# A change to a kernel

A Trainium2 kernel in raw Bass. Each change is traced through the code before it is run; then its result is given, and at the end why.

## The inputs

From the reference program:

~~~python
kernel_name = 'mk_cond_seq_d1_seqx_r2_598c37'
~~~

The reference program's inputs, by name, type and shape:

~~~text
x: float32 [64, 128, 512]
itok_B_34_63: int32 [64]
fside_Bx16xSxS_0: float32 [64, 16, 128, 128]
mask_Bx1xSxS_bk0: bool [64, 1, 128, 128]
L0_cond_W_ada: float32 [512, 1024]
L0_cond_b_ada: float32 [1024]
L0_cond_Wq: float32 [512, 512]
L0_cond_bq: float32 [512]
L0_cond_Wk: float32 [512, 512]
L0_cond_bk: float32 [512]
L0_cond_Wv: float32 [512, 512]
L0_cond_bv: float32 [512]
L0_cond_Wo: float32 [512, 512]
L0_cond_bo: float32 [512]
L0_cond_W1: float32 [512, 2048]
L0_cond_b1: float32 [2048]
L0_cond_W2: float32 [2048, 512]
L0_cond_b2: float32 [512]
L0_cond_g2: float32 [512]
L0_cond_beta2: float32 [512]
~~~

## The kernel

This version passes the check below. Parts that the changes do not touch are left out, as marked.

~~~python
import math
from collections import namedtuple
from contextlib import ExitStack
import numpy as np
import concourse.bass as bass
from concourse import mybir
F32 = mybir.dt.float32
F32R = mybir.dt.float32r
I32 = mybir.dt.int32
U8 = mybir.dt.uint8
ACT = mybir.ActivationFunctionType
ALU = mybir.AluOpType
P = 128
# ... lines 14 to 21 left out
DMA = 16
def at_least(eng, sem, count):
    if isinstance(count, int) and count <= 0:
        return
    eng.wait_ge(sem, count)
def variance(dve, st, part, mean, ve, stats_ok, done, var_ready, n, rows):
    even, odd, half = st[:, :, 0:3], st[:, :, 3:6], rows // 2
    at_least(dve, *stats_ok)
    dve.tensor_tensor(part[:, 0, :], even[:, :, 1], odd[:, :, 1], ALU.subtract)
    dve.tensor_tensor(part[:, 1, :], even[:, :, 2], odd[:, :, 2], ALU.add)
    dve.tensor_tensor(part[:, 2, :], even[:, :, 1], odd[:, :, 1], ALU.add).then_inc(done, 1)
    at_least(dve, done, n * 3 + 1)
    dve.tensor_tensor(part[:, 3, :], part[:, 0, :], part[:, 0, :], ALU.mult)
    dve.tensor_scalar(mean, part[:, 2, :], 0.5, None, ALU.mult).then_inc(done, 1)
    at_least(dve, done, n * 3 + 2)
    dve.scalar_tensor_tensor(out=part[:, 0, :], in0=part[:, 3, :], scalar=half / 2.0, in1=part[:, 1, :],
                             op0=ALU.mult, op1=ALU.add).then_inc(done, 1)
    at_least(dve, done, n * 3 + 3)
    dve.tensor_scalar(ve, part[:, 0, :], 1.0 / rows, EPS, ALU.mult, ALU.add).then_inc(var_ready, 1)
# ... lines 41 to 44 left out
class FirstNorm:
    def __init__(self, nc, ctx, hold, x, ident, psX):
        sb = lambda name, shape, dt=F32: ctx.enter_context(nc.sbuf_tensor(name, shape, dt))
        sem = lambda name: hold.enter_context(nc.semaphore(name))
        B, _, DM = x.shape
        self.DM, self.CH, self.ident, self.psX = DM, DM // P, ident, psX
        self.rows = x.rearrange("b s n -> s b n")
        self.xin, self.xn = sb("xin", [P, 2, 2, DM]), sb("xn", [P, 2, DM])
        self.xres, self.adab = sb("xres", [P, 4, 2, DM]), sb("adab", [P, 2, 2 * DM])
        self.st, self.part = sb("st", [P, 2, 6]), sb("part", [P, 4, 2])
        self.mean, self.ve, self.rstd, self.expo = sb("mean", [P, 2]), sb("ve", [P, 2]), sb("rstd", [P, 2]), sb("expo", [P, 2])
        self.xT = [[sb(f"xT{u}_{n}", [P, self.CH, 2 * P], F32R) for n in ("hi", "lo")] for u in range(2)]
        self.x_in = [sem(f"x_in{u}") for u in range(2)]
        self.bn_done, self.part_done, self.var_ready, self.rstd_ready, self.xn_ready = (
            sem("bn_done"), sem("part_done"), sem("var_ready"), sem("rstd_ready"), sem("xn_ready"))
        self.adab_in = [sem(f"adab_in{b}") for b in range(2)]
        self.res_half, self.res_ready = sem("res_half"), sem("res_ready")
        self.xt_done, self.x_hi, self.x_split = sem("xt_done"), sem("x_hi"), sem("x_split")
        self.w_low = {n: sem(f"w{n}_low") for n in "vkq"}
        self.offsets_ready = sem("offsets_ready")
    def load(self, sp, q, u):
# ... lines 66 to 72 stand in the diff
        for b in range(2):
            dve.bn_stats(self.st[:, b, :], self.xin[:, u, b, :]).then_inc(self.bn_done, 1)
    def spread(self, dve, q):
        at_least(dve, self.xn_ready, q * 2)
        at_least(dve, self.rstd_ready, q)
        variance(dve, self.st, self.part, self.mean[:, :], self.ve[:, :], (self.bn_done, q * 2 + 2),
                 self.part_done, self.var_ready, q, self.DM)
# ... lines 80 to 82 left out
    def normalize(self, dve, q, u, b):
        at_least(dve, self.rstd_ready, q + 1)
        at_least(dve, self.res_half, q * 2 + (b - 1))
        dve.tensor_scalar(self.xn[:, b, :], self.xin[:, u, b, :], self.mean[:, b:b + 1], self.rstd[:, b:b + 1],
                          ALU.subtract, ALU.mult).then_inc(self.xn_ready, 1)
# ... lines 88 to 97 stand in the diff
        for c in range(self.CH):
            last = pe.transpose(self.psX[:, c, :], self.xres[:, slot, b, c * P:(c + 1) * P], self.ident[:, :])
        last.then_inc(self.xt_done, 1)
    def high(self, act, q, u, b):
        at_least(act, self.xt_done, q * 2 + (b + 1))
        act.activation(self.xT[u][0][:, :, b * P:(b + 1) * P], self.psX[:, :, :], ACT.Copy).then_inc(self.x_hi, 1)
    def low(self, dve, q, u, b):
        at = slice(b * P, (b + 1) * P)
        at_least(dve, self.x_hi, q * 2 + (b + 1))
        dve.tensor_tensor(self.xT[u][1][:, :, at], self.psX[:, :, :], self.xT[u][0][:, :, at].bitcast(F32),
                          ALU.subtract).then_inc(self.x_split, 1)
A_TYPE = ((4, 0, ALU.add, 3), (5, 4, ALU.subtract, 1), (6, 1, ALU.subtract, 0), (7, 2, ALU.subtract, 5))
# ... lines 110 to 114 left out
        to, a, op, b = kind[m]
# ... lines 116 to 126 left out
class SecondNorm:
    def __init__(self, nc, ctx, hold, resid, ident, psX, NB, FF, r0, r, hTf, T):
        sb = lambda name, shape, dt=F32: ctx.enter_context(nc.sbuf_tensor(name, shape, dt))
        sem = lambda name: hold.enter_context(nc.semaphore(name))
        DM = resid.shape[2]
        self.DM, self.CH, self.NB, self.ident, self.psX = DM, DM // P, NB, ident, psX
        self.rows = resid.rearrange("b s n -> s b n")
        self.r0, self.r, self.hTf, self.T = r0, r, hTf, T
        self.st, self.part, self.mean, self.ve = sb("st2", [P, NB, 6]), sb("part2", [P, 4, NB]), sb("mean2", [P, NB]), sb("ve2", [P, NB])
        self.rstd, self.expo, self.g2_c, self.be_c = sb("rstd2", [P, NB]), sb("expo2", [P, NB]), sb("g2_c", [P, self.CH]), sb("be_c", [P, self.CH])
        self.b1_c = sb("b1_c", [P, FF // P])
# ... lines 138 to 145 left out
    def load(self, sp, n):
        if not isinstance(n, int) or n > 1:
            at_least(sp, self.xt_done, n * 4)
        sp.dma_start(self.of(n)[:, :, :], self.rows[:, bass.ds(n * self.NB, self.NB), :]).then_inc(self.r_in, DMA)
    def statistics(self, dve, n, b):
        at_least(dve, self.r_in, (n + 1) * DMA)
        dve.bn_stats(self.st[:, b, :], self.of(n)[:, b, :]).then_inc(self.bn_done, 1)
    def spread(self, dve, n):
        at_least(dve, self.hn_ready, n * self.NB)
        at_least(dve, self.rstd_ready, n)
        variance(dve, self.st, self.part, self.mean[:, :], self.ve[:, :], (self.bn_done, n * self.NB + self.NB),
                 self.part_done, self.var_ready, n, self.DM)
# ... lines 158 to 161 left out
    def normalize(self, dve, n, b):
        at_least(dve, self.rstd_ready, n + 1)
        dve.tensor_scalar(self.of(n)[:, b, :], self.of(n)[:, b, :], self.mean[:, b:b + 1], self.rstd[:, b:b + 1],
                          ALU.subtract, ALU.mult).then_inc(self.hn_ready, 1)
# ... lines 166 to 171 left out
    def transpose(self, pe, n, e, half):
        at_least(pe, self.hn_ready, n * self.NB + (2 * half + 2))
        at_least(pe, self.xt_copied, e * 2 + half if self.early(n) else 4 + max(0, e * 2 + half - 1) if isinstance(n, int) and n == 1 else n * 4 + (e * 2 + half - 1))
        for kb in range(2):
            for i in range(2):
                c = e + 2 * kb
                last = pe.transpose(self.bank(n, half)[:, kb * 2 + i, :], self.of(n)[:, 2 * half + i, c * P:(c + 1) * P], self.ident[:, :])
        last.then_inc(self.xt_done, 1)
# ... lines 180 to 183 left out
        for kb, to in enumerate(((1, 2), (0, 3))[half]):
# ... lines 185 to 191 left out
    def high(self, act, n, u, e, piece):
        at_least(act, self.xt_copied, n * 4 + (e * 2 + 2))
        if piece:
            at_least(act, self.t_sums, n * 2 + (e + 1))
        ops = (RAW, COMBINED)[piece]
        act.activation(self.T[u][:, 0, ops, e, :], self.turned(n, e)[:, ops.start + 1:ops.stop + 1, :], ACT.Copy).then_inc(self.t_hi, 1)
    def low(self, dve, n, u, e, piece):
        at_least(dve, self.t_hi, (n * 2 + e) * 2 + (piece + 1))
        ops = (RAW, COMBINED)[piece]
        dve.tensor_tensor(self.T[u][:, 1, ops, e, :], self.turned(n, e)[:, ops.start + 1:ops.stop + 1, :],
                          self.T[u][:, 0, ops, e, :].bitcast(F32), ALU.subtract).then_inc(self.t_ready, 1)
class Weights:
    AT = (3, 4, 5, 6, 7, 1, 0, 2)
    def __init__(self, nc, hold, d, raw, wc, units):
        sem = lambda name: hold.enter_context(nc.semaphore(name))
# ... lines 207 to 215 left out
    def load(self, sp, m):
        if m in (6, 7):
            sp.wait_ge(self.w_ready, 2 * ((1, 4)[m - 6] + 1))
        elif m >= self.units + 2:
            sp.wait_ge(self.w_ready, 2 * (m - 1))
        t, done = self.raw[self.place(m)][0], self.raw_in[self.place(m)]
        if m < self.units:
            for q, (a, b) in enumerate(((1, 0), (0, 0), (0, 1), (1, 1))):
                sp.dma_start(t[:, q, :].rearrange("p (c f) -> p c f", c=2), self.rows1[:, b, a, m, :, :]).then_inc(done, DMA)
        else:
            j = m - self.units
            sp.dma_start(t[:, 0, :], self.rows2[0, j, :, 1, :]).then_inc(done, DMA)
            sp.dma_start(t[:, 1, :], self.rows2[0, j, :, 0, :]).then_inc(done, DMA)
            sp.dma_start(t[:, 2:4, :], self.rows2[1, j, :, :, :]).then_inc(done, DMA)
# ... lines 230 to 235 left out
    def high(self, act, m, piece):
        at_least(act, self.raw_in[self.place(m)], self.arrived(m))
        if piece:
            at_least(act, self.w_sums, m + 1)
        act.activation(self.wc[:, self.AT[m % self.units], 0, (RAW, COMBINED)[piece], :], self.of(m, piece), ACT.Copy).then_inc(self.w_hi, 1)
    def low(self, dve, m, piece):
        at_least(dve, self.w_hi, 2 * m + piece + 1)
# ... lines 243 to 249 stand in the diff
    ident = norm.ident
    with ExitStack() as ctx:
        sb = lambda name, shape, dt=F32: ctx.enter_context(nc.sbuf_tensor(name, shape, dt))
        sem = lambda name: hold.enter_context(nc.semaphore(name))
        names = "vkq"
        bo_row, bo_col, bo_rep = sb("bo_row", [B, DM]), sb("bo_col", [P, CH]), sb("bo_rep", [P, CH, P])
        pick, share = sb("pick", [P, 4, P]), sb("share", [P, 2, CH])
        psB = [ctx.enter_context(nc.psum_tensor(f"psB{i}", [P, DM], F32)) for i in range(2)]
        shift_ok, bo_ok, shares_done, share_used = sem("shift_ok"), sem("bo_ok"), sem("shares_done"), sem("share_used")
        raw = [sb(f"raw_{n}", [P, CH, DM]) for n in names]
        split_w = [w["qkvo".index(n)] for n in names]
        w_ada = sb("w_ada", [P, CH, 2 * DM])
        b_ada = sb("b_ada", [B, 2 * DM])
        bq_raw = sb("bq_raw", [P, CH])
        t_int = sb("t_int", [P, 1], I32)
        col = sb("col", [P, 8])
        quarter = sb("quarter", [P, 2])
        q_hi = sb("q_hi", [P, 1], F32R)
        freqs, angle, turns, rest = (sb(n, [P, HALF]) for n in ("freqs", "angle", "turns", "rest"))
        emb, expm, gate = (sb(n, [P, HALF]) for n in ("emb", "expm", "gate"))
# ... lines 270 to 276 stand in the diff
            sem("quarter_ok"), sem("rest_ok"), sem("chain"), sem("gate_turned"), sem("embT_ok"), sem("ada_done"),
            sem("ada_ok"), sem("rows_out"), sem("w_hi"))
        def by_slot(t, c):
# ... lines 280 to 282 left out
        def low(eng, i, chunks):
            eng.wait_ge(w_hi, i + 1)
            for c in chunks:
                if names[i] == "v":
                    last = eng.tensor_tensor(split_w[i][1][:, c, :], raw[i][:, c, :], split_w[i][0][:, c, :].bitcast(F32), ALU.subtract)
                else:
                    last = eng.tensor_tensor(in_slots(split_w[i][1], c), by_slot(raw[i], c),
                                             in_slots(split_w[i][0], c).bitcast(F32), ALU.subtract)
            last.then_inc(norm.w_low[names[i]], 1)
        @block.sync
        def _(sp):
            for half in (slice(0, B), slice(B, 2 * B)):
                sp.dma_start(t_int[half, :], d["t"].rearrange("(b a) -> b a", a=1)).then_inc(small_in, DMA)
            sp.dma_start(freqs[:, :], d["freqs"].rearrange("(a f) -> a f", a=1).to_broadcast([P, HALF])).then_inc(small_in, DMA)
            norm.load(sp, 0, 0)
            sp.dma_start(w_ada[:, :, :], d["W_ada"].rearrange("(c p) n -> p c n", p=P)).then_inc(ada_in, DMA)
            with nc.allow_non_contiguous_dma(reason="bias columns"):
                for t, name in ((bq_raw, "bq"), (bk_c, "bk")):
# ... lines 301 to 303 left out
            for i, n in enumerate(names):
                sp.dma_start(raw[i][:, :, :], d["W" + n].rearrange("(c p) n -> p c n", p=P)).then_inc(w_in[i], DMA)
                if i == 0:
# ... lines 307 to 319 stand in the diff
                for c, unit in enumerate((1.0, TWO_PI)):
                    pool.memset(quarter[a * B:(a + 1) * B, c:c + 1], 0.25 * unit * a).then_inc(quarter_ok, 1)
            pool.wait_ge(quarter_ok, 4)
            pool.memset(norm.expo[:, :], -0.5).then_inc(quarter_ok, 1)
            pool.memset(ident[:, :], 0.0).then_inc(ident_ok, 1)
# ... lines 325 to 335 stand in the diff
            def high(i):
                act.wait_ge(w_in[i], DMA)
                if names[i] == "v":
                    act.activation(split_w[i][0][:, :, :], raw[i][:, :, :], ACT.Copy).then_inc(w_hi, 1)
                    return
                for c in range(CH):
                    last = act.activation(in_slots(split_w[i][0], c), by_slot(raw[i], c), ACT.Copy)
                last.then_inc(w_hi, 1)
            act.wait_ge(rest_ok, 1)
            act.activation(emb[:, :], rest[:, :], ACT.Sin).then_inc(sin_ok, 1)
            act.wait_ge(sin_ok, 1)
# ... lines 347 to 352 stand in the diff
            pe.wait_ge(gate_ok, 1)
            for c in range(CH // 2):
                last = pe.transpose(psT[:, c, :], gate[:, c * P:(c + 1) * P], ident[:, :])
            last.then_inc(gate_turned, 1)
            pe.wait_ge(embT_ok, 1)
# ... lines 358 to 374 stand in the diff
            def then(ins):
                count[0] += 1
                ins.then_inc(chain, 1)
# ... lines 378 to 380 left out
            then(dve.tensor_scalar(col[:, 1:2], col[:, 0:1], 1.0 / NUM_STEPS, None, ALU.mult))
            then(dve.tensor_copy(q_hi[:, :], col[:, 1:2]))
            then(dve.tensor_tensor(col[:, 2:3], col[:, 1:2], q_hi[:, :].bitcast(F32), ALU.subtract))
            then(dve.scalar_tensor_tensor(out=col[:, 3:4], in0=q_hi[:, :].bitcast(F32), scalar=-NUM_STEPS,
                                          in1=col[:, 0:1], op0=ALU.mult, op1=ALU.add))
            then(dve.scalar_tensor_tensor(out=col[:, 4:5], in0=col[:, 2:3], scalar=-NUM_STEPS,
                                          in1=col[:, 3:4], op0=ALU.mult, op1=ALU.add))
            then(dve.scalar_tensor_tensor(out=col[:, 5:6], in0=col[:, 4:5], scalar=1.0 / NUM_STEPS,
                                          in1=col[:, 1:2], op0=ALU.mult, op1=ALU.add))
            then(dve.tensor_scalar(col[:, 6:7], col[:, 5:6], RESCALE, None, ALU.mult))
            then(dve.tensor_scalar(angle[:, :], freqs[:, :], col[:, 6:7], None, ALU.mult))
            k, r = turns[:, :], rest[:, :]
            dve.wait_ge(quarter_ok, 5)
            then(dve.tensor_scalar(k, angle[:, :], 1.0 / TWO_PI, quarter[:, 0:1], ALU.mult, ALU.add))
            then(dve.tensor_scalar(k, k, ROUND, None, ALU.add))
            then(dve.tensor_scalar(k, k, ROUND, None, ALU.subtract))
            then(dve.scalar_tensor_tensor(out=r, in0=k, scalar=-PI_A, in1=angle[:, :], op0=ALU.mult, op1=ALU.add))
            then(dve.scalar_tensor_tensor(out=r, in0=k, scalar=-PI_B, in1=r, op0=ALU.mult, op1=ALU.add))
            then(dve.scalar_tensor_tensor(out=r, in0=k, scalar=-PI_C, in1=r, op0=ALU.mult, op1=ALU.add))
            then(dve.tensor_scalar(r, r, quarter[:, 1:2], None, ALU.add))
            dve.tensor_scalar(r, r, 3.1415925, -3.1415925, ALU.min, ALU.max).then_inc(rest_ok, 1)
            norm.statistics(dve, 0, 0)
            norm.spread(dve, 0)
            dve.wait_ge(exp_ok, 1)
            then(dve.tensor_scalar(expm[:, :], expm[:, :], 1.0, None, ALU.add))
            then(dve.reciprocal(expm[:, :], expm[:, :]))
            dve.tensor_tensor(gate[:, :], emb[:, :], expm[:, :], ALU.mult).then_inc(gate_ok, 1)
            norm.normalize(dve, 0, 0, 0)
            dve.wait_ge(gate_turned, 1)
            dve.tensor_copy(embT[:, :, :, :], psT[:, :, :].rearrange("p c (a b) -> p a c b", a=2)).then_inc(embT_ok, 1)
# ... lines 411 to 432 stand in the diff
Half = namedtuple("Half", "attn prev done mask bias proj value turn gains stats load norm tail last split_o first_o begin end")
def half(p, b, pairs):
    t, batches = p * 2 + b, pairs * 2
    batch, pair = (lambda m: 0 <= m < batches), (lambda q: 0 <= q < pairs)
    return Half(attn=batch(t), prev=batch(t - 1), done=batch(t - 2), mask=batch(t + 1), bias=batch(t + 2), proj=pair(p + 1),
                value=0 if p == pairs - 1 else 2 if pair(p + 1) and p != pairs - 2 else None,
                turn=pair(p + 2), gains=pair(p + 3), stats=b == 0 and pair(p + 3), load=b == 0 and pair(p + 4), norm=batch(t + 5),
                tail=p == pairs - 1, last=t == batches, split_o=t == -1, first_o=t == 1, begin=t if t < 0 else None, end=t - batches if p >= pairs - 4 else None)
def steady(b):
    return Half(attn=True, prev=True, done=True, mask=True, bias=True, proj=True, value=2, turn=True, gains=True, stats=b == 0, load=b == 0,
                norm=True, tail=False, last=False, split_o=False, first_o=False, begin=None, end=None)
def attention_part(nc, block, hold, d, w, norm, ada_rows, resid, psD, bq_s, bk_c, bv_bc, raw_o, wo_in, second, weights):
    B, S, DM = d["x"].shape
    H = d["bias"].shape[1]
    HD, CH = DM // H, DM // P
    HG = P // HD
    G = H // HG
    PAIRS, UNROLL = B // 2, 4
    wq, wk, wv, wo = w
    with ExitStack() as ctx:
        sb = lambda name, shape, dt=F32: ctx.enter_context(nc.sbuf_tensor(name, shape, dt))
        sem = lambda name: hold.enter_context(nc.semaphore(name))
        kf, qf = sb("kf", [P, 2, G, 2 * P]), sb("qf", [P, 2, G, 2 * P])
        v = sb("v", [P, 2, 2, DM])
        bias = sb("bias", [P, 2, H, S])
        mask = sb("mask", [P, 2, S], U8)
        mneg = sb("mneg", [P, 2, S])
        s = sb("s", [P, 2, H, S])
        nmx, sums, rinv = sb("nmx", [P, 2, H]), sb("sums", [P, 2, H]), sb("rinv", [P, 2, H])
        pT = sb("pT", [P, H, P])
        cT = [sb(f"cT_{n}", [P, G, P], F32R) for n in ("hi", "lo")]
        rout = sb("rout", [P, 2, DM])
        psS = [ctx.enter_context(nc.psum_tensor(f"psS{i}", [P, HG, S], F32)) for i in range(G)]
        psC = ctx.enter_context(nc.psum_tensor("psC", [P, G, P], F32))
# ... lines 467 to 476 left out
        ident = norm.ident
# ... lines 478 to 492 left out
        def normalize_p(eng, t, b, g, done=prob_ready):
            heads = slice(HG * g, HG * g + HG)
            at_least(eng, rinv_ready, t * G + (g + 1))
            eng.tensor_tensor(s[:, b, heads, :], s[:, b, heads, :],
                               rinv[:, b, heads].unsqueeze(2).to_broadcast([P, HG, S]), ALU.mult).then_inc(done, 1)
        @block.sync
        def _(sp):
# ... lines 500 to 507 left out
            def load_first_group():
# ... lines 509 to 511 left out
                second.load(sp, 0)
                with nc.allow_non_contiguous_dma(reason="columns of gains and offsets"):
                    for t, name in ((second.g2_c, "g2"), (second.be_c, "beta2"), (second.b1_c, "b1")):
                        sp.dma_start(t[:, :], d[name].rearrange("(c p) -> p c", p=P)).then_inc(second.cols_in, DMA)
            def step(p, u, b, on):
                t = p * 2 + b
                if on.done:
                    store(t - 2, b)
                if on.bias:
                    load_bias(t + 2, p + 1, b)
                if on.load:
                    norm.load(sp, p + 4, u % 2)
                if on.gains:
                    norm.load_gains(sp, ada_rows, p + 3, b)
                if on.end == -8:
                    load_first_group()
                if on.end == -7:
                    weights.load(sp, 0)
                if on.end == -2:
                    sp.wait_ge(second.xt_done, 4)
                    weights.load(sp, 1)
                    sp.wait_ge(q_done, PAIRS * G)
                    second.load(sp, 1)
                if on.end == 0:
                    for m in (2, 3):
                        sp.wait_ge(second.t_ready, 2 * (m - 1))
                        weights.load(sp, m)
                if on.end == 1:
                    for m in (4, 5):
                        weights.load(sp, m)
            run(sp, step)
        @block.gpsimd
        def _(pool):
            def add_mask(q, b, g):
                at_least(pool, bias_in[b], (q + 1) * (2 * DMA))
                at_least(pool, neg_ready[b], q + 1)
                heads = slice(HG * g, HG * g + HG)
                pool.tensor_tensor(bias[:, b, heads, :], bias[:, b, heads, :],
# ... lines 550 to 556 stand in the diff
                if on.end in (-2, -1):
                    second.sums(pool, 0, on.end + 2)
                if on.mask:
                    for g in range(G - 1):
# ... lines 561 to 567 left out
                if on.stats:
# ... lines 569 to 581 left out
        @block.scalar
        def _(act):
            def copy_k(q, u, a):
                at_least(act, k_done, q * G + (a + 1))
                at_least(act, qk_done, (q - 1) * 2)
                act.activation(kf[:, u, a, :], psD[1 - a % 2][:, 0:2 * P], ACT.Identity, bias=bk_c[:, a:a + 1]).then_inc(k_copied, 1)
            def copy_q(q, u, a):
                at_least(act, q_done, q * G + (a + 1))
                act.activation(qf[:, u, a, :], psD[1 - a % 2][:, 0:2 * P], ACT.Identity, bias=bq_s[:, a:a + 1],
# ... lines 591 to 601 left out
            def step(p, u, b, on):
# ... lines 603 to 606 left out
                if on.end in (-2, -1):
                    act.wait_ge(q_done, PAIRS * G)
                    second.high(act, 0, 0, 0, on.end + 2)
# ... lines 610 to 625 left out
                if on.end == -3:
                    second.copy(act, 0, 1, 0)
                if on.attn:
# ... lines 629 to 635 stand in the diff
                if on.split_o:
                    act.wait_ge(wo_in, DMA)
                    act.activation(wo[0][:, :, :], raw_o[:, :, :], ACT.Copy).then_inc(wo_hi, 1)
# ... lines 639 to 643 left out
                if on.end == 0:
                    act.wait_ge(v_done, B)
                    for piece in range(2):
                        second.high(act, 0, 0, 1, piece)
                        weights.high(act, 0, piece)
            act.wait_ge(norm.offsets_ready, 1)
            run(act, step)
        @block.vector
        def _(dve):
            def add_bv(m, u, b):
                at_least(dve, v_done, m + 1)
                at_least(dve, pv_done, m - 3)
                dve.tensor_tensor(v[:, u, b, :], psD[1][:, :], bv_bc[:, :], ALU.add).then_inc(v_ready, 1)
            def scores(t, p, b, g):
# ... lines 658 to 661 left out
                dve.tensor_tensor(s[:, b, heads, :], psS[g][:, :, :], bias[:, b, heads, :], ALU.add).then_inc(score_ready, 1)
# ... lines 663 to 671 left out
            def negate_mask(q, b):
                at_least(dve, mask_in[b], (q + 1) * DMA)
                at_least(dve, bias_ready[b], q * G)
                dve.tensor_scalar(mneg[:, b, :], mask[:, b, :], LOWEST, None, ALU.mult).then_inc(neg_ready[b], 1)
# ... lines 676 to 679 left out
            def add_residual(t, q, slot, b):
                at_least(dve, o_done, t + 1)
                at_least(dve, r_out[b], q * DMA)
                dve.tensor_tensor(rout[:, b, :], psD[0][:, :], norm.xres[:, slot, b, :], ALU.add).then_inc(r_ready, 1)
            def first_half(p, u, b, on):
                t = p * 2 + b
                if on.tail:
# ... lines 687 to 697 left out
                    if b:
                        dve.wait_ge(v_done, B)
                    second.low(dve, 0, 0, 0, b)
                elif on.last:
# ... lines 702 to 704 left out
                    for m in range(second.NB):
                        second.statistics(dve, 1, m)
# ... lines 707 to 722 left out
                            highest(t, b, g)
            def second_half(p, u, b, on):
                t = p * 2 + b
# ... lines 726 to 738 stand in the diff
                if on.attn:
# ... lines 740 to 746 stand in the diff
                if on.value == 2:
                    add_bv(t + 2, (u + 1) % 2, b)
                if on.value == 0:
# ... lines 750 to 752 left out
                if on.end == -7:
                    for m in range(second.NB):
                        second.statistics(dve, 0, m)
                    second.spread(dve, 0)
                if on.end in (-6, -5):
                    for m in range(2):
                        second.normalize(dve, 0, (on.end + 6) * 2 + m)
                if on.end == 0:
                    for piece in range(2):
                        second.low(dve, 0, 0, 1, piece)
                        weights.low(dve, 0, piece)
                if on.split_o:
                    dve.wait_ge(wo_hi, 1)
                    dve.tensor_tensor(wo[1][:, :, :], raw_o[:, :, :], wo[0][:, :, :].bitcast(F32),
# ... lines 767 to 789 left out
        @block.tensor
        def _(pe):
# ... lines 792 to 809 left out
            def transpose_p(t, b, g, more):
# ... lines 811 to 818 left out
                for a in range(HG):
                    last = pe.transpose(psS[g][:, a, :], s[:, b, HG * g + a, :], ident[:, :])
# ... lines 821 to 831 left out
            def project_v(m, x, b):
                at_least(pe, norm.x_split, m + 1)
                at = slice(b * P, (b + 1) * P)
                for c in range(CH):
                    last = three(psD[1][:, :], [n[:, c, at] for n in x], [n[:, c, :] for n in wv], c == 0, c == CH - 1)
                last.then_inc(v_done, 1)
            def project_t(q, x, a, wm, done):
                if a == 0:
                    at_least(pe, norm.x_split, q * 2 + 2)
                for c in range(CH):
                    last = three(psD[1 - a % 2][:, 0:2 * P], [n[:, c, a * P:(a + 1) * P] for n in wm],
                                 [n[:, c, :] for n in x], c == 0, c == CH - 1)
                last.then_inc(done, 1)
            def project_o(t):
                at_least(pe, ctx_split, t + 1)
                for c in range(CH):
                    last = three(psD[0][:, :], [n[:, c, :] for n in cT], [n[:, c, :] for n in wo], c == 0, c == CH - 1)
                last.then_inc(o_done, 1)
            def step(p, u, b, on):
                t, q = p * 2 + b, p + 1
                x, copied = norm.xT[(u + 1) % 2], q_copied if b else k_copied
# ... lines 853 to 858 stand in the diff
                        at_least(pe, k_copied, q * G + 3)
                    project_t(q, x, 0, wm, done)
                if on.end == -1:
# ... lines 862 to 866 left out
                if on.proj:
                    if on.done:
                        at_least(pe, r_ready, t - 1)
                    elif b:
# ... lines 871 to 879 left out
                if on.proj:
                    at_least(pe, copied, q * G + 1)
                    project_t(q, x, 2, wm, done)
                    at_least(pe, copied, q * G + 2)
# ... lines 884 to 890 stand in the diff
                if on.value == 2:
                    at_least(pe, copied, q * G + 3)
                    project_v(t + 2, x, b)
                if on.end == -4:
                    pe.wait_ge(norm.x_split, B)
# ... lines 896 to 915 left out
def feed_part(nc, block, hold, d, norm, weights, places, resid, gated, psX, out):
    B, S, DM = d["x"].shape
    NB, J, wc, T, b1_c, ident = norm.NB, weights.units, weights.wc, norm.T, norm.b1_c, norm.ident
    GROUPS = B // NB
    LAST, K, H = GROUPS - 1, GROUPS * J, 2 * P
    with ExitStack() as ctx:
        sem = lambda name: hold.enter_context(nc.semaphore(name))
# ... lines 923 to 925 left out
        bank = lambda name: ctx.enter_context(nc.psum_tensor(name, [P, 512], F32))
# ... lines 927 to 968 left out
        def after(k, i=None):
# ... lines 970 to 991 left out
        def _(sp):
            def store_g(k, s):
                at_least(sp, g_sums, k + 1)
                sp.dma_start(gated_units[:, bass.ds(k, 1), 0:4 * H], gu[:, s, :, :].rearrange("p q n -> p (q n)").unsqueeze(1)).then_inc(g_out[s], DMA)
                sp.dma_start(gated_units[:, bass.ds(k, 1), 4 * H:], s1p[:, s % 2, :].unsqueeze(1)).then_inc(g_out[s], DMA)
            def load_g(k, s):
                t = columns(k, s)
                sp.dma_start(t[:, 6, :].unsqueeze(1), gated_units[:, bass.ds(k, 1), 0:H]).then_inc(g_in[s], DMA)
                sp.dma_start(t[:, 1:5, :].rearrange("p q n -> p (q n)").unsqueeze(1), gated_units[:, bass.ds(k, 1), H:]).then_inc(g_in[s], DMA)
# ... lines 1001 to 1036 left out
            def down(n, j, u, first):
# ... lines 1038 to 1044 left out
                if first and j == 1:
                    sp.wait_ge(s_ready, 4)
                    sp.dma_start(b2_bc[:, :], d["b2"].rearrange("(a f) -> a f", a=1).to_broadcast([P, DM])).then_inc(b2_in, DMA)
# ... lines 1048 to 1060 left out
            for b in range(2):
                sp.wait_ge(norm.stored[b], B // 2 * DMA)
# ... lines 1063 to 1068 left out
        def _(pool):
            def c22_u4(k, s):
                at_least(pool, u3_ready, k + 1)
                at_least(pool, p5_copied, k + 1)
                pool.tensor_tensor(gu[:, s, 3, :], gu[:, s, 2, :], p5c[:, :], ALU.add).then_inc(c22_ready, 1)
                pool.tensor_tensor(gu[:, s, 0, :], gu[:, s, 0, :], p5c[:, :], ALU.add).then_inc(u4_ready, 1)
            def gather(k, s):
# ... lines 1076 to 1078 left out
                pool.tensor_tensor(s1p[:, s % 2, :], gu[:, s, 0, :], gu[:, s, 3, :], ALU.add).then_inc(g_first, 1)
                at_least(pool, g_first, k + 1)
                pool.tensor_tensor(gu[:, s, 0, :], gu[:, s, 1, :], gu[:, s, 0, :], ALU.subtract).then_inc(g_sums, 1)
            def up(n, j, u, first):
# ... lines 1083 to 1085 left out
                if first and j == 2:
                    for b in range(2):
                        pool.wait_ge(norm.stored[b], B // 2 * DMA)
# ... lines 1089 to 1117 left out
            def finish(n, u, m):
# ... lines 1119 to 1123 left out
                pool.tensor_tensor(to, to, by, ALU.add).then_inc(y_part, 1)
# ... lines 1125 to 1139 left out
            for m, (to, by) in enumerate(((r11, c1), (r11, e2), (r21, u3d), (r21, e4))):
# ... lines 1141 to 1143 left out
                pool.tensor_tensor(to, to, by, ALU.add).then_inc(last_pool, 1)
        @block.scalar
        def _(act):
# ... lines 1147 to 1199 left out
            def high(k, s, piece):
                t, ops = columns(k, s), (RAW, COMBINED)[piece]
                if piece:
                    at_least(act, s_sums, k + 1)
                else:
                    at_least(act, g_in[s], ((k - s) // 4 + 1) * 2 * DMA)
                    at_least(act, acc_done, (k - 1) * 7)
                act.activation(gs[s % 2][:, 0, ops, :], t[:, ops.start + 1:ops.stop + 1, :], ACT.Copy).then_inc(s_hi, 1)
# ... lines 1208 to 1226 left out
        def _(dve):
            def u2_u3(k, s):
# ... lines 1229 to 1231 left out
                dve.tensor_tensor(gu[:, s, 0, :], psU[6][:, 0:H], p1c[:, :], ALU.add).then_inc(u2_ready, 1)
                at_least(dve, up_done, after(k, 7))
                at_least(dve, u2_ready, k + 1)
                dve.tensor_tensor(gu[:, s, 2, :], psU[7][:, 0:H], gu[:, s, 0, :], ALU.add).then_inc(u3_ready, 1)
            def c11(k, s):
                at_least(dve, up_done, after(k, 2))
                dve.tensor_tensor(gu[:, s, 1, :], psU[2][:, 0:H], p1c[:, :], ALU.add).then_inc(c11_ready, 1)
            def c21(k, s):
                at_least(dve, up_done, after(k, 4))
                at_least(dve, c22_ready, k + 1)
                dve.tensor_tensor(gu[:, s, 2, :], psU[4][:, 0:H], gu[:, s, 2, :], ALU.add).then_inc(c21_ready, 1)
            def c12(k, s):
                at_least(dve, up_done, after(k, 3))
                at_least(dve, u4_ready, k + 1)
                dve.tensor_tensor(gu[:, s, 0, :], psU[3][:, 0:H], gu[:, s, 0, :], ALU.add).then_inc(c12_ready, 1)
            def early(n, j, u, first):
                if first:
                    if j == 2:
                        for b in range(2):
                            dve.wait_ge(norm.stored[b], B // 2 * DMA)
# ... lines 1252 to 1315 left out
            def low(k, s, piece):
                t, ops = columns(k, s), (RAW, COMBINED)[piece]
                at_least(dve, s_hi, 2 * k + (piece + 1))
                dve.tensor_tensor(gs[s % 2][:, 1, ops, :], t[:, ops.start + 1:ops.stop + 1, :],
                                  gs[s % 2][:, 0, ops, :].bitcast(F32), ALU.subtract).then_inc(s_ready, 1)
            def drain(n, u, m):
# ... lines 1322 to 1332 left out
                dve.tensor_tensor(to, two(acc[i]), by, ALU.add).then_inc(drained, 1)
# ... lines 1334 to 1348 left out
            for m, (to, by) in enumerate(((u2d, e5), (r12, u2d), (e5, u3d), (r22, e5))):
                at_least(dve, drained, LAST * 5 + 5)
                at_least(dve, last_dve, m)
                dve.tensor_tensor(to, to, by, ALU.add).then_inc(last_dve, 1)
        @block.tensor
        def _(pe):
# ... lines 1355 to 1365 left out
            def up(n, j, u, first):
# ... lines 1367 to 1369 left out
                for i in UP_ORDER:
# ... lines 1371 to 1376 left out
                    if first and j == 0 and i == 3:
                        pe.wait_ge(norm.rows_ready, B)
# ... lines 1379 to 1409 left out
def layer(nc, d, out):
    B, S, DM = d["x"].shape
    CH, H = DM // P, d["bias"].shape[1]
    assert S == P and DM == 4 * P and H == 16 and B % 4 == 0
    resid = nc.dram_tensor("resid", [B, S, DM], F32, kind="Internal").ap()
    ada_rows = nc.dram_tensor("ada_rows", [B, 2 * DM], F32, kind="Internal").ap()
    gated = nc.dram_tensor("gated", [B // 4, 8, P, 10 * P], F32, kind="Internal").ap()
    with ExitStack() as hold, nc.Block() as block, ExitStack() as whole:
        shared = lambda name, shape, dt=F32: whole.enter_context(nc.sbuf_tensor(name, shape, dt))
        ident = shared("ident", [P, P])
        def at_once(*tensors):
            with ExitStack() as used:
                return [used.enter_context(nc.sbuf_tensor(name, shape, dt)) for name, shape, dt in tensors]
# ... lines 1423 to 1429 left out
        wo = [shared(f"wo_{part}", [P, CH, DM], F32R) for part in ("hi", "lo")]
        raw_o = shared("raw_o", [P, CH, DM])
        shared("end_T1", [P, 1024])
        turn = [whole.enter_context(nc.psum_tensor(f"turn{i}", [P, CH, P], F32)) for i in range(2)]
        w = at_once(*((f"w{n}_{part}", [P, CH, DM], F32R) for n in "qkv" for part in ("hi", "lo")))
# ... lines 1435 to 1443 left out
        second = SecondNorm(nc, whole, hold, resid, ident, turn, 4, d["W1"].shape[1], r0, r, hTf, [T0, T1])
# ... lines 1445 to 1448 left out
        with ExitStack() as ctx:
            sb = lambda name, shape, dt=F32: ctx.enter_context(nc.sbuf_tensor(name, shape, dt))
            bq_s, bk_c, bv_bc = sb("bq_s", [P, CH]), sb("bk_c", [P, CH]), sb("bv_bc", [P, DM])
            wo_in = hold.enter_context(nc.semaphore("wo_in"))
            psD = [ctx.enter_context(nc.psum_tensor("psD0", [P, DM], F32)), turn[1][:, :, :].rearrange("p c k -> p (c k)")]
            first = FirstNorm(nc, ctx, hold, d["x"], ident, turn[0])
            xin, adab = (t.rearrange("p (s n) -> p s n", s=8) for t in (
                first.xin[:, :, :, :].rearrange("p u b n -> p (u b n)"), first.adab[:, :, :].rearrange("p b n -> p (b n)")))
            second.turned_early = [xin, adab]
# ... lines 1458 to 1464 stand in the diff
    n: f"L0_cond_{n}" for n in ("W_ada", "b_ada", "Wq", "bq", "Wk", "bk", "Wv", "bv", "Wo", "bo",
                                "W1", "b1", "W2", "b2", "g2", "beta2")}
def kernel(**inputs):
# ... lines 1468 to 1482 left out
~~~

## The check

Each version is built for the chip and then run in the instruction-level simulator with its race detector on. The run must end, and the outputs must be finite and agree with the reference within bounds. A version can fail by a data race, a semaphore race, a deadlock, NaN or inf, wrong values, a read of memory that it has not written, or a refusal by the build. The simulator fills memory that was never written with NaN and refuses most reads of bytes that still belong to an earlier tile.

## Change 1, to the kernel above

~~~diff
--- before.py
+++ after.py
@@ -66,7 +66,8 @@
         at_least(sp, self.xn_ready, (q - 1) * 2)
         sp.dma_start(self.xin[:, u, :, :], self.rows[:, bass.ds(q * 2, 2), :]).then_inc(self.x_in[u], DMA)
     def load_gains(self, sp, ada_rows, q, b):
-        at_least(sp, self.res_ready, (q - 1) * 2 + (b + 1))
+        if not (isinstance(q, int) and q == 1):
+            at_least(sp, self.res_ready, (q - 1) * 2 + (b + 1))
         sp.dma_start(self.adab[:, b, :], ada_rows[bass.ds(q * 2 + b, 1), :].to_broadcast([P, 2 * self.DM])).then_inc(self.adab_in[b], DMA)
     def statistics(self, dve, q, u):
         at_least(dve, self.x_in[u], ((q - u) // 2 + 1) * DMA)
@@ -88,10 +89,16 @@
     def residual(self, pool, q, slot, b):
         out = self.xres[:, slot, b, :]
         at_least(pool, self.xn_ready, q * 2 + (b + 1))
-        at_least(pool, self.adab_in[b], (q + 1) * DMA)
+        at_least(pool, self.adab_in[b], q * DMA)
         pool.tensor_tensor(out, self.xn[:, b, :], self.adab[:, b, 0:self.DM], ALU.mult).then_inc(self.res_half, 1)
         at_least(pool, self.res_half, q * 2 + (b + 1))
         pool.tensor_tensor(out, out, self.adab[:, b, self.DM:], ALU.add).then_inc(self.res_ready, 1)
+    def first_residual(self, dve, b, gain, shift):
+        out = self.xres[:, 0, b, :]
+        dve.wait_ge(self.xn_ready, b + 1)
+        dve.tensor_tensor(out, self.xn[:, b, :], gain, ALU.mult).then_inc(self.res_half, 1)
+        dve.wait_ge(self.res_half, b + 1)
+        dve.tensor_tensor(out, out, shift, ALU.add).then_inc(self.res_ready, 1)
     def transpose(self, pe, q, slot, b):
         at_least(pe, self.res_ready, q * 2 + (b + 1))
         at_least(pe, self.x_split, q * 2 + b)
@@ -243,7 +250,7 @@
         ops, at = (RAW, COMBINED)[piece], self.AT[m % self.units]
         dve.tensor_tensor(self.wc[:, at, 1, ops, :], self.of(m, piece), self.wc[:, at, 0, ops, :].bitcast(F32),
                           ALU.subtract).then_inc(self.w_ready, 1)
-def setup_part(nc, block, hold, d, w, norm, ada_rows, bq_s, bk_c, bv_bc, raw_o, wo_in):
+def setup_part(nc, block, hold, d, w, norm, ada_rows, psD, bq_s, bk_c, bv_bc, raw_o, wo_in):
     B, DM = d["x"].shape[0], d["x"].shape[2]
     HALF, CH, HD = DM // 2, DM // P, DM // 16
     assert 2 * B == P
@@ -270,7 +277,10 @@
         embT = sb("embT", [P, 2, CH // 2, B])
         ada = sb("ada", [B, 2 * DM])
         psT = ctx.enter_context(nc.psum_tensor("psT", [P, CH // 2, 2 * B], F32))
-        psA = ctx.enter_context(nc.psum_tensor("psA", [B, 2, DM], F32))
+        psA = ctx.enter_context(nc.psum_tensor("psA", [P, 2, DM], F32))
+        one_row = sb("one_row", [B, 2, P])
+        rows = [(psA[:, 0, :], psA[:, 1, :]), (psD[0][:, :], psD[1][:, :])]
+        one_row_ok, rows_spread = sem("one_row_ok"), sem("rows_spread")
         small_in, ada_in, bias_in, w_in = sem("small_in"), sem("ada_in"), sem("row_bias_in"), [sem(f"w_in{i}") for i in range(3)]
         ident_ok, gate_ok, sin_ok, exp_ok = sem("ident_ok"), sem("gate_ok"), sem("sin_ok"), sem("exp_ok")
         quarter_ok, rest_ok, chain, gate_turned, embT_ok, ada_done, ada_ok, rows_out, w_hi = (
@@ -307,13 +317,13 @@
                     sp.dma_start(b_ada[:, :], d["b_ada"].rearrange("(a f) -> a f", a=1).to_broadcast([B, 2 * DM])).then_inc(bias_in, DMA)
                     sp.dma_start(bv_bc[:, :], d["bv"].rearrange("(a f) -> a f", a=1).to_broadcast([P, DM])).then_inc(bias_in, DMA)
                     sp.dma_start(bo_row[:, :], d["bo"].rearrange("(a f) -> a f", a=1).to_broadcast([B, DM])).then_inc(bias_in, DMA)
+            norm.load(sp, 1, 1)
             sp.dma_start(raw_o[:, :, :], d["Wo"].rearrange("(c p) n -> p c n", p=P)).then_inc(wo_in, DMA)
             sp.wait_ge(ada_ok, 2)
             sp.dma_start(ada_rows, ada[:, :]).then_inc(rows_out, DMA)
             sp.wait_ge(rows_out, DMA)
-            for b in range(2):
-                norm.load_gains(sp, ada_rows, 0, b)
-            norm.load(sp, 1, 1)
+            sp.wait_ge(norm.w_low["k"], 1)
+            sp.wait_ge(norm.w_low["q"], 2)
         @block.gpsimd
         def _(pool):
             for a in range(2):
@@ -325,11 +335,14 @@
             pool.wait_ge(ident_ok, 1)
             pool.affine_select(out=ident[:, :], in_=ident[:, :], compare_op=ALU.not_equal, fill=1.0,
                                base=0, pattern=[[-1, P]], channel_multiplier=1).then_inc(ident_ok, 1)
+            pool.wait_ge(ident_ok, 2)
+            pool.tensor_copy(one_row[:, :, :], ident[0:B, 0:2].unsqueeze(2).to_broadcast([B, 2, P])).then_inc(one_row_ok, 1)
             pool.wait_ge(quarter_ok, 5)
             norm.root(pool, 0)
             pool.wait_ge(bias_in, 12 * DMA)
             pool.tensor_copy(bo_rep[:, :, :], bo_col[:, :].unsqueeze(2).to_broadcast([P, CH, P])).then_inc(bo_ok, 1)
             pool.tensor_tensor(b_ada[:, DM:], b_ada[:, DM:], bo_row[:, :], ALU.add).then_inc(shift_ok, 1)
+            low(pool, 1, range(CH))
             low(pool, 2, range(CH // 2, CH))
         @block.scalar
         def _(act):
@@ -347,6 +360,8 @@
             act.activation(expm[:, :], emb[:, :], ACT.Exp, scale=-1.0).then_inc(exp_ok, 1)
             for i in range(3):
                 high(i)
+            for b in range(2):
+                norm.high(act, 0, 0, b)
         @block.tensor
         def _(pe):
             pe.wait_ge(ident_ok, 2)
@@ -358,17 +373,28 @@
             pe.wait_ge(ada_in, DMA)
             for h in range(2):
                 for c in range(CH):
-                    last = pe.matmul(psA[:, h, :], embT[:, c // 2, c % 2, :], w_ada[:, c, h * DM:(h + 1) * DM],
+                    last = pe.matmul(psA[0:B, h, :], embT[:, c // 2, c % 2, :], w_ada[:, c, h * DM:(h + 1) * DM],
                                      start=(c == 0), stop=(c == CH - 1))
                 last.then_inc(ada_done, 1)
-            pe.wait_ge(bo_ok, 1)
-            for i in range(3):
-                pe.wait_ge(w_in[i], DMA)
-                if i == 2:
-                    pe.wait_ge(share_used, 1)
+            pe.wait_ge(one_row_ok, 1)
+            for h in range(2):
+                pe.wait_ge(ada_ok, h + 1)
+                for b in range(2):
+                    pe.matmul(rows[b][h], one_row[:, b, :], ada[:, h * DM:(h + 1) * DM], start=True, stop=True).then_inc(rows_spread, 1)
+            def share(i):
                 for c in range(CH):
                     last = pe.matmul(psB[i % 2][:, :], bo_rep[:, c, :], raw[i][:, c, :], start=(c == 0), stop=(c == CH - 1))
                 last.then_inc(shares_done, 1)
+            norm.transpose(pe, 0, 0, 0)
+            pe.wait_ge(bo_ok, 1)
+            pe.wait_ge(w_in[0], DMA)
+            share(0)
+            norm.transpose(pe, 0, 0, 1)
+            pe.wait_ge(w_in[1], DMA)
+            share(1)
+            pe.wait_ge(w_in[2], DMA)
+            pe.wait_ge(share_used, 1)
+            share(2)
         @block.vector
         def _(dve):
             count = [0]
@@ -411,22 +437,29 @@
             low(dve, 0, range(CH))
             dve.wait_ge(bias_in, 12 * DMA)
             dve.wait_ge(ada_done, 1)
-            dve.scalar_tensor_tensor(out=ada[:, 0:DM], in0=psA[:, 0, :], scalar=1.0, in1=b_ada[:, 0:DM],
+            dve.scalar_tensor_tensor(out=ada[:, 0:DM], in0=psA[0:B, 0, :], scalar=1.0, in1=b_ada[:, 0:DM],
                                      op0=ALU.add, op1=ALU.add).then_inc(ada_ok, 1)
             dve.wait_ge(ada_done, 2)
             dve.wait_ge(shift_ok, 1)
-            dve.tensor_tensor(ada[:, DM:], psA[:, 1, :], b_ada[:, DM:], ALU.add).then_inc(ada_ok, 1)
-            low(dve, 1, range(CH))
-            dve.wait_ge(shares_done, 1)
-            dve.scalar_tensor_tensor(out=bv_bc[:, :], in0=psB[0][:, :], scalar=-1.0, in1=bv_bc[:, :],
-                                     op0=ALU.mult, op1=ALU.add).then_inc(share_used, 1)
-            low(dve, 2, range(CH // 2))
+            dve.tensor_tensor(ada[:, DM:], psA[0:B, 1, :], b_ada[:, DM:], ALU.add).then_inc(ada_ok, 1)
+            norm.normalize(dve, 0, 0, 1)
+            for b in range(2):
+                dve.wait_ge(rows_spread, b + 3)
+                norm.first_residual(dve, b, *rows[b])
             def share_of(i, bias):
                 dve.wait_ge(shares_done, i + 1)
                 then(dve.tensor_tensor(pick[:, :, :].rearrange("p a (i d) -> p a i d", i=4), psB[i % 2][:, :].rearrange("p (i a d) -> p a i d", i=4, a=4),
                                        ident[:, :].rearrange("p (i d) -> p i d", i=4).unsqueeze(1).to_broadcast([P, 4, 4, HD]), ALU.mult))
                 then(dve.tensor_reduce(share[:, i - 1, :], pick[:, :, :], mybir.AxisListType.X, ALU.add))
                 then(dve.tensor_tensor(bias, bias, share[:, i - 1, :], ALU.subtract))
+            norm.low(dve, 0, 0, 0)
+            low(dve, 2, range(CH // 2))
+            dve.wait_ge(shares_done, 1)
+            dve.scalar_tensor_tensor(out=bv_bc[:, :], in0=psB[0][:, :], scalar=-1.0, in1=bv_bc[:, :],
+                                     op0=ALU.mult, op1=ALU.add).then_inc(share_used, 1)
+            norm.low(dve, 0, 0, 1)
+            norm.statistics(dve, 1, 1)
+            norm.spread(dve, 1)
             share_of(1, bk_c[:, :])
             share_of(2, bq_raw[:, :])
             dve.tensor_scalar(bq_s[:, :], bq_raw[:, :], HD ** -0.5, None, ALU.mult).then_inc(norm.offsets_ready, 1)
@@ -550,7 +583,7 @@
                                    mneg[:, b, :].unsqueeze(1).to_broadcast([P, HG, S]), ALU.add).then_inc(bias_ready[b], 1)
             def step(p, u, b, on):
                 t = p * 2 + b
-                if on.turn:
+                if on.turn and on.begin not in (-4, -3):
                     norm.residual(pool, p + 2, (u + 2) % UNROLL, b)
                 if on.prev and not on.last:
                     normalize_p(pool, t - 1, 1 - b, G - 1)
@@ -629,7 +662,7 @@
                     exps(t, b, 1)
                 if on.proj:
                     copy(*kq, 3)
-                if on.turn:
+                if on.turn and on.begin not in (-4, -3):
                     norm.high(act, p + 2, u % 2, b)
                 if on.attn:
                     exps(t, b, 2)
@@ -726,13 +759,13 @@
                 if on.norm:
                     if b:
                         norm.normalize(dve, p + 3, (u + 3) % 2, 0)
-                    else:
+                    elif on.begin != -4:
                         norm.normalize(dve, p + 2, u % 2, 1)
-                if on.stats:
+                if on.stats and on.begin != -4:
                     norm.statistics(dve, p + 3, (u + 3) % 2)
                 if on.attn:
                     invert(t, b, 0)
-                if on.stats:
+                if on.stats and on.begin != -4:
                     norm.spread(dve, p + 3)
                 if on.prev:
                     context(t - 1)
@@ -740,7 +773,7 @@
                     invert(t, b, 1)
                 if on.end == -1:
                     normalize_p(dve, t, b, 1, prob_dve)
-                if on.turn:
+                if on.turn and on.begin not in (-4, -3):
                     norm.low(dve, p + 2, u % 2, b)
                 if on.begin == -2:
                     dve.wait_ge(norm.w_low["q"], 2)
@@ -853,6 +886,8 @@
                 wm, done = (wq, q_done) if b else (wk, k_done)
                 if on.begin is not None and on.proj:
                     pe.wait_ge(norm.w_low["q" if b else "k"], 2 if b else 1)
+                    if not b:
+                        pe.wait_ge(norm.w_low["q"], 2)
                 if on.proj:
                     at_least(pe, v_ready, t + 2 if on.value is not None else B - 2)
                     if on.value is None and b:
@@ -884,7 +919,7 @@
                     project_t(q, x, 3, wm, done)
                 if on.prev:
                     pv(t - 1, (u - 1 + b) % 2, 1 - b)
-                if on.turn:
+                if on.turn and on.begin not in (-4, -3):
                     norm.transpose(pe, p + 2, (u + 2) % UNROLL, b)
                 if on.begin == -2:
                     pe.wait_ge(norm.w_low["v"], 1)
@@ -1458,7 +1493,7 @@
             raws = [(raw_a[:, :, :], first.xn[:, :, :].rearrange("p b (s n) -> p (b s) n", n=2 * P))]
             raws += [slots(t) for t in (raw_d, xin, adab, raw_b, raw_c, raw2_0, raw2_1)]
             weights = Weights(nc, hold, d, raws, wc, 8)
-            setup_part(nc, block, hold, d, w, first, ada_rows, bq_s, bk_c, bv_bc, raw_o, wo_in)
+            setup_part(nc, block, hold, d, w, first, ada_rows, psD, bq_s, bk_c, bv_bc, raw_o, wo_in)
             attention_part(nc, block, hold, d, w, first, ada_rows, resid, psD, bq_s, bk_c, bv_bc, raw_o, wo_in, second, weights)
         feed_part(nc, block, hold, d, second, weights, places, resid, gated, turn, out)
 _INS = {"x": "x", "t": "itok_B_34_63", "bias": "fside_Bx16xSxS_0", "mask": "mask_Bx1xSxS_bk0"} | {
~~~

### Trace

1. The hunks, in order.
 - `load_gains`: drops its `res_ready` wait when q is the int 1 (SP; `adab`, `adab_in`).
 - `residual`: `adab_in` count is now `q * DMA`. New `first_residual` (DVE; `xn`, `xres` slot 0, `res_half`, `res_ready`).
 - `setup_part`: takes `psD`. `psA` grows to P partitions. New `one_row`, `rows`, `one_row_ok`, `rows_spread`.
 - SP setup: `norm.load(sp, 1, 1)` moves up, gains for q=0 go, waits on `w_low` k and q come in.
 - Pool: fills `one_row` and takes over `low(pool, 1, ...)`.
 - ACT: `norm.high(act, 0, 0, b)` joins setup.
 - PE: four row-spreading matmuls, the q=0 transposes, `share(i)` reordered.
 - DVE: q=0's second normalize, q=0 residual and low, and q=1 statistics and spread, join setup.
 - `attention_part`: the same work is skipped at `begin` -4 and -3. PE gains a wait for `w_low["q"]` 2.
 - `layer`: passes `psD`.

2. PSUM space. `turn` 2 banks, `psD0` 1, `psB` 2, `psT` 1, `psA` 2: eight. `psA` had two banks before too, since partitions do not change the bytes per partition. It fits.

3. Row spread. `one_row[k, b, m]` is `ident[k, b]`, so `one_row[:, b, :]` as stationary [64,128] against `ada[:, h*DM...]` [64,512] gives row b on all 128 partitions. It is fp32 on both sides, one bank out. Pool fills `one_row` after `ident_ok` 2, and PE waits `one_row_ok` 1. For h=0, b=0 the output overwrites `psA[:, 0, :]`; PE waits `ada_ok` 1, which the DVE read of that bank raises. For h=1 it waits 2. DVE may still read bank 1 while PE writes bank 0; the banks differ. `rows_spread` counts 1 (b0,h0), 2 (b1,h0), 3 (b0,h1), 4 (b1,h1), and DVE waits `b + 3`, so both halves are present. Closed.

4. `first_residual` operands: `xn` in SBUF, `gain` in PSUM, one PSUM tensor input, which the Trainium skill's PSUM page allows VectorE. `gain` holds the +1.0 from the `scalar_tensor_tensor`; `shift` holds bias plus `bo`. The read-after-write on `out` is held by `dve.wait_ge(self.res_half, b + 1)`. Closed.

5. Two engines raise `res_half` and `res_ready`. Can a Pool increment mix with DVE's? Pool's first is q=1, after `xn_ready` 3. DVE issues that normalize after `low(0,0,1)`, which waits `x_hi` 2, behind `xt_done` 2, behind PE's wait for `res_ready` 2. DVE's increments are over. Closed by that chain.

6. Deadlock in setup. PE: transpose 0 needs `res_ready` 1; share 0 needs `bo_ok` and `w_in[0]`; transpose 1 needs `x_split` 1, from DVE `norm.low(0,0,0)`, from ACT `high` after `xt_done` 1. ACT's three weight copies themselves wait for DMA alone. DVE then does `low(dve, 2, ...)`, needs `shares_done` 1, raises `share_used`; `norm.low(0,0,1)` needs transpose 1, which precedes share 1. PE share 2 needs `share_used` 1, already raised. `statistics(1,1)` needs the moved load, queued with no wait (`(q-1)*2` is 0). Pool needs `var_ready` 1 from the earlier spread, and raises `shift_ok` before its `low` calls. No cycle.

7. Counts after the skips. At t=-4, p=-2: the residual, high, transpose and low for q=0 are skipped for both b, and setup did them with slot 0 and `xT[0]`, which p=-1 reads as `xT[(u+1)%2]`. `spread(1)` waits `xn_ready` 2, `rstd_ready` 1, `bn_done` 4. `normalize(1,1,0)` at t=-3 waits `res_half` 1. `adab_in[b]` at q=1 is 16 after the first gains load, matching `q * DMA`. Gains q=2, b=0 waits `res_ready` 3. Closed.

8. Removed waits on SP. Before, `load_gains(1, b)` waited `res_ready` 1 and 2. Those came from Pool's q=0 residuals; the second needed `xn_ready` 2, raised by DVE's `normalize(0,0,1)` in attention step t=-4, queued after `share_of(2, ...)`, which waits `shares_done` 3. So SP at step t=-2 was behind all of PE's reads of `raw`. What carries that order now?

9. SP's printed waits now: `ada_ok` 2, `rows_out`, `w_low["k"]` 1, `w_low["q"]` 2; at t=-4 `norm.load(2)` waits `xn_ready` 2, met inside setup by the new normalize; gains q=1 at t=-4 and -3 wait for nothing. At t=-2 `on.bias` is `batch(0)`, so `load_bias(0, 0, 0)` comes first, ahead of `norm.load(3)` (`xn_ready` 4) and gains 2 (`res_ready` 3).

10. Does `bias` sit on setup memory still in use? Both parts open their own stack over the same base after `FirstNorm`. Setup: `bo_row` 2048, `bo_col` 16, `bo_rep` 2048, `pick` 2048, `share` 32, so about 6.2 KB; then `raw_v`, `raw_k`, `raw_q` of 8192 each put `raw_q` near 22592 to 30784, `w_ada` above it. Attention: `kf` 8192, `qf` 8192, `v` 8192, so `bias` starts at 24576 and its slot 0 runs to 32768. Under stack allocation this covers most of `raw_q`; small padding does not change that.

11. Who reads `raw_q` last? ACT `high(2)` and both `low(…, 2, …)` are covered by `w_low["q"]` 2. PE's `share(2)` also reads it: `raw[i][:, c, :]` with i=2. PE issues it after `pe.wait_ge(share_used, 1)`, and DVE raises `share_used` after its `low(dve, 2, ...)`. So `w_low["q"]` can reach 2 before `share(2)` even starts. Nothing from `shares_done` 3 or `offsets_ready` reaches SP in the printed lines before the bias load. The DMA writes `raw_q` bytes that PE may still read.

12. Could a left-out line close it? Lines 500 to 507 hold `store` and `load_bias`; a wait there for `offsets_ready` would close it, and is not visible. In the version before, the gains wait already gave the order, so the passing code needed none. ACT has its own printed `act.wait_ge(norm.offsets_ready, 1)`; SP has no such printed line before `run(sp, step)`.

13. Other overlays. `kf` and `qf` are written by ACT after `offsets_ready`. `v` is written after `v_done`, past PE's own `share(2)` and the new q wait. `one_row` and `ada` are read by PE before `rows_spread` 4, which precedes DVE's `low(dve, 2, ...)` and so SP's q wait. `psD` and `psA` reads end before `res_ready` 2. These close.

14. Weighing. Arithmetic, counts and progress hold. The one open fault is the bias load at t=-2 over `raw_q` against PE's `share(2)`, unordered once the gains wait is dropped. It rests on stack addresses and on no hidden wait in `load_bias`. The forecast is a data race in SBUF.

Verdict before the run: it fails with a data race (chance of passing: 27 in 100).

### Result

The version failed with a data race.

~~~text
RaceCondition: Single-core race (core 0)
READ(raw_q) without proper synchronization with prior op WRITE(bias) that updates bias_in0 to 16, but this READ only waited on bias_in0 >= 0. The prior op is SDMA packets on HWDGE queue of SP (qSPDynamicHW) engines 0,1,2,3,4,5,6,7,8,9,10,11,12,13,14,15 (#26 on engine 0).
Prior Instruction I-311 :  SP DMACopy out=[dt.float32@bias_set:[[4096, 128], [128, 8], [1, 128]]] in=[dt.float32@in_bias_set:[[128, 128], [16384, 8], [1, 128]]] queue=qSPDynamicHW mode=Copy oob_is_err=True cce_op=AluOpType.bypass single_packet=False ant_dge_precooked=True  update:S[bias_in0]+=16
Current Instruction I-177 :  PE Matmult wait:S[share_used]>=1 out=[dt.float32@psB0_set:[[512, 128], [1, 512]]] in=[dt.float32@raw_q_set:[[2048, 128], [1, 512]], dt.float32@bo_rep_set:[[512, 128], [1, 128]]] start_tensor_calc=True stop_tensor_calc=False tile_size=(128, 128) tile_position=(0, 0) 
~~~

## Trying a fix

Steps 8 to 11 found this fault. The message's prior write is SP's DMA I-311 into `bias`, which raises `bias_in0` to 16. The current read is PE's I-177, the `share(2)` matmul on `raw_q` that waits for `share_used` 1. SP needs an order after that read before its first `load_bias`.

~~~diff
--- before.py
+++ after.py
@@ -551,4 +551,6 @@
                 if on.done:
                     store(t - 2, b)
+                if on.begin == -2:
+                    sp.wait_ge(norm.offsets_ready, 1)
                 if on.bias:
                     load_bias(t + 2, p + 1, b)
~~~

`offsets_ready` 1 follows DVE's `share_of(2, ...)`, which waits for `shares_done` 3, so the bias DMA at t=-2 comes after PE's last read of `raw_q`. The gains for q=1 remain early, since they write `adab`, which setup leaves alone. No setup work needs an SP instruction queued behind the new wait, so no cycle is expected. The remaining risk is another overlay or a count in left-out lines that the first race hid. Chance of passing: 80 in 100.

The patched version passed the check.

The pass confirms that `offsets_ready` 1 closes the reported race and that setup still ends; the patched version was not run on a chip. The patch cures the fault. It gives slightly more order than `share(2)` needs, since `shares_done` 3 would cover that read. It gives up overlap of the first bias load with DVE's last offset work. The gains for q=1 keep their dropped wait.

## Why change 1 failed

A load into reused bytes must come after every old reader. Before the change, SP's waits for `xn_ready` 2 and `res_ready` 2 gave that order, because q=0's second normalize stood in attention, behind `share_of(2, ...)`. Setup now raises both counts earlier. The Trainium skill's architecture page calls unsynchronised access to the same memory a real hazard, so the result on a chip can be wrong: `bq_raw` could take a wrong share.

The trace in hindsight. Steps 10 and 11 decided it. Step 14's "unordered once the gains wait is dropped" is false: with that wait kept, `res_ready` 2 would now come from `first_residual`, which PE's second transpose awaits before `share(1)` and `share(2)`, so it would order nothing. Step 12's "the gains wait already gave the order" is incomplete: `norm.load(2)` waiting for `xn_ready` 2 gave it too. Moving the normalize removed both.

Step 12 rested on the left-out `load_bias` lines and step 10 on stack allocation; the message bears both out. The patched version's pass supports the counts and progress of steps 3 to 7. The trace named no second fault, and the run showed none.

To carry over. When work that raises a semaphore moves ahead of other work on its queue, check every remote wait on that semaphore for ordering it gave by accident, especially before loads into reused memory; each reader of the old buffer, matmuls included, must be ordered before the load.
